# A change to a kernel

A Trainium2 kernel in raw Bass. Each change is traced through the code before it is run; then its result is given, and at the end why.

## The inputs

The reference program's inputs, by name, type and shape:

~~~text
x: float32 [8, 128, 256]
ctx_2048: float32 [8, 128, 256]
L0_xattn_encoding: float32 [2, 1, 1, 256, 8]
L0_xattn_Wq: float32 [128, 128]
L0_xattn_bq: float32 [128]
L0_xattn_Wk: float32 [128, 128]
L0_xattn_bk: float32 [128]
L0_xattn_Wv: float32 [128, 128]
L0_xattn_bv: float32 [128]
L0_xattn_Wm: float32 [128, 128]
L0_xattn_bm: float32 [128]
L0_ffn_gate_w: float32 [64, 256]
L0_ffn_w13: float32 [64, 256, 256]
L0_ffn_w2: float32 [64, 256, 128]
L1_ffn_router_w: float32 [16, 256]
L1_ffn_expert_bias: float32 [16]
L1_ffn_gate_proj: float32 [16, 256, 224]
L1_ffn_up_proj: float32 [16, 256, 224]
L1_ffn_down_proj: float32 [16, 224, 256]
~~~

## The kernel

This version passes the check below. Parts that the changes do not touch are left out, as marked.

~~~python
from contextlib import ExitStack
import numpy as np
import concourse.bass as bass
from concourse import mybir
P = 128
B = 8
D = 256
TOKENS = B * P
H = 16
HD = P // H
EPS = 1e-5
NEWTON = 3
GROUPS = ((0,), (1, 2), (3, 4, 5), (6, 7))
MOST = max(len(g) for g in GROUPS)
# ... lines 15 to 20 left out
DEEP = 4
ONES_PAIR = float(np.array([0x3F803F80], np.uint32).view(np.float32)[0])
VW = 32
F32 = mybir.dt.float32
BF16 = mybir.dt.bfloat16
I32 = mybir.dt.int32
# ... lines 27 to 30 left out
class Layer:
    def __init__(self, name, experts, chosen, inter, unroll):
        self.name, self.experts, self.chosen, self.inter, self.unroll = name, experts, chosen, inter, unroll
        self.chunks = -(-inter // P)
        self.width = inter // self.chunks
        self.lists = TOKENS // P
        self.columns = experts * self.lists
        most = TOKENS * chosen // P + experts - 1
        self.tiles = -(-most // unroll) * unroll
        self.least = TOKENS * chosen // P
        assert self.width * self.chunks == inter and self.tiles <= P
LAYER0 = Layer("l0_", 64, 8, 128, 8)
LAYER1 = Layer("l1_", 16, 4, 224, 6)
class Link:
    def __init__(self, engine, semaphore):
        self.engine, self.semaphore, self.count = engine, semaphore, 0
    def free(self, instruction):
        self.count += 1
        instruction.then_inc(self.semaphore, 1)
    def __call__(self, instruction):
        self.free(instruction)
        self.engine.wait_ge(self.semaphore, self.count)
class Space:
    def __init__(self, nc, stack, prefix):
        self.nc, self.stack, self.prefix = nc, stack, prefix
        self.semaphores = []
        stack.callback(self.clear)
    def sbuf(self, name, shape, dtype):
        return self.stack.enter_context(self.nc.sbuf_tensor(self.prefix + name, shape, dtype))
    def psum(self, name, shape, dtype=F32):
        return self.stack.enter_context(self.nc.psum_tensor(self.prefix + name, shape, dtype))
    def sem(self, name):
        self.semaphores.append(self.nc.alloc_semaphore(self.prefix + name))
        return self.semaphores[-1]
    def clear(self):
        if self.semaphores:
            self.nc.clear_and_free_semaphores(self.semaphores)
            self.nc.all_engine_barrier()
def span(group):
    return slice(group[0], group[-1] + 1)
class Norm:
    def __init__(self, nc, s, name, most):
# ... lines 73 to 79 stand in the diff
            link.free(nc.vector.bn_stats(self.stats[:, j, :], x[:, b, :]))
        link.engine.wait_ge(link.semaphore, link.count)
# ... lines 82 to 96 stand in the diff
class Operands:
    SLOTS = TERMS + PARTS
    FIRST, MIDDLE, LOW = slice(0, 7, 6), slice(3, 8, 4), slice(5, 9, 3)
    LOADS = PARTS + 1
    def __init__(self, s, parts_dram):
        self.parts_dram = parts_dram
        self.q = [s.sbuf(f"q_in{n}", [ROWS, H * D], BF16) for n in range(DEEP)]
        self.k = [s.sbuf(f"k_in{n}", [ROWS, H * D], BF16) for n in range(DEEP)]
        self.v = s.sbuf("v_in", [P, B, 2, H, VW], F32)
        self.parts = [s.sbuf(f"parts{n}", [P, self.SLOTS, D], BF16) for n in range(3)]
        self.stored = [s.sem(f"stored{n}") for n in range(3)]
        self.loaded = [s.sem(f"loaded{n}") for n in range(DEEP)]
        self.rows_set = s.sem("rows_set")
    def set_rows(self, nc, pool, n):
        nc.gpsimd.memset(self.k[n][0:TOP].bitcast(F32), 0.0)
        nc.gpsimd.memset(self.q[n][0:TOP].bitcast(F32), 0.0).then_inc(self.rows_set, 1)
        pool.wait_ge(self.rows_set, 2 * n + 1)
        nc.gpsimd.memset(self.k[n][TOP:ROWS].bitcast(F32), ONES_PAIR).then_inc(self.rows_set, 1)
# ... lines 115 to 120 stand in the diff
        row = 0
        for i in range(PARTS):
            m = PARTS - i
            k_from = self.parts_dram[b, TERMS:TERMS + m].rearrange("t (d h) n -> (t d) (h n)", h=H)
            engine.dma_start(self.k[n][row:row + m * HD, :], k_from).then_inc(self.loaded[n], 16)
            row += m * HD
def project_phase(nc, x, x_all, ctx, weights, biases, rotary, operands):
    parts_dram, parts, stored = operands.parts_dram, operands.parts, operands.stored
    with ExitStack() as stack:
        s = Space(nc, stack, "pj_")
        w = s.sbuf("w", [P, 4, P], F32)
        w_turned = s.sbuf("w_turned", [P, 2, P], F32)
        bias = s.sbuf("bias", [P, 7], F32)
# ... lines 134 to 140 left out
        full = [s.sbuf(f"full{n}", [P, 2, D], F32) for n in range(3)]
# ... lines 142 to 144 left out
        consts_loaded, link_v, x_loaded, c_loaded = (s.sem(n) for n in ("consts_loaded", "link_v", "x_loaded", "c_loaded"))
        first_x_loaded, first_c_loaded = s.sem("first_x_loaded"), s.sem("first_c_loaded")
        w_ready, normed, projected, roped = s.sem("w_ready"), s.sem("normed"), s.sem("projected"), s.sem("roped")
        summed, high_cut, rest_ready, mid_cut, low_cut = (
            s.sem(n) for n in ("summed", "high_cut", "rest_ready", "mid_cut", "low_cut"))
        ones_set, v_kept = s.sem("ones_set"), s.sem("v_kept")
        block = stack.enter_context(nc.Block())
        @block.sync
        def _(sp):
            sp.dma_start(x_all[:, 0, :], x[0]).then_inc(first_x_loaded, 16)
            sp.dma_start(w[:], weights).then_inc(consts_loaded, 16)
            sp.dma_start(c_in[:, 0, :], ctx[0]).then_inc(first_c_loaded, 16)
            sp.dma_start(bias[:], biases).then_inc(consts_loaded, 16)
            sp.dma_start(rot[:], rotary).then_inc(consts_loaded, 16)
            sp.dma_start(x_all[:, 1:, :], x[1:].rearrange("b p n -> p b n")).then_inc(x_loaded, 16)
            sp.dma_start(c_in[:, 1:, :], ctx[1:].rearrange("b p n -> p b n")).then_inc(c_loaded, 16)
            for b in range(B):
# ... lines 162 to 167 stand in the diff
            for b in range(B):
                n = b % 2
                if b >= 2:
                    pe.wait_ge(roped, b - 1)
                    pe.wait_ge(v_kept, b - 1)
                pe.wait_ge(normed, b + 1)
# ... lines 174 to 184 left out
        def _(dve):
# ... lines 186 to 189 left out
            for t in range(2):
                to = w_turned[:, t, :].rearrange("p (j s h) -> p j s h", s=2, h=H)
                of = w[:, t, :].rearrange("p (j s h) -> p j s h", s=2, h=H)
# ... lines 193 to 197 left out
            dve.wait_ge(normed, 1)
            norm(link, tuple(range(1, B)), x_all, x_norm, normed)
            for b in range(B):
# ... lines 201 to 213 left out
                nc.vector.tensor_tensor(full[b % 3][:], straight[:], turned[:], ALU.add).then_inc(summed, 1)
        @block.gpsimd
        def _(pool):
            def cut_low(b):
                n = b % 3
                pool.wait_ge(mid_cut, b + 1)
                nc.gpsimd.tensor_tensor(parts[n][:, Operands.LOW, :], rest[n][:], parts[n][:, Operands.MIDDLE, :],
                                        ALU.subtract).then_inc(low_cut, 1)
            for b in range(B):
                nc.gpsimd.memset(operands.v[:, b], 1.0).then_inc(ones_set, 1)
            for n in range(DEEP - 1):
                operands.set_rows(nc, pool, n)
            for b in range(B):
                n = b % 3
                pool.wait_ge(high_cut, b + 1)
                if b >= 3:
                    pool.wait_ge(low_cut, b - 2)
                nc.gpsimd.tensor_tensor(rest[n][:], full[n][:], parts[n][:, Operands.FIRST, :], ALU.subtract).then_inc(rest_ready, 1)
# ... lines 232 to 238 stand in the diff
                nc.scalar.activation(parts[b % 3][:, q_slot:q_slot + times, :], of[:, 0:1, :].broadcast_to([P, times, D]), ACT.Copy)
                return nc.scalar.activation(parts[b % 3][:, k_slot, :], of[:, 1, :], ACT.Copy)
            def cut_mid(b):
                act.wait_ge(rest_ready, b + 1)
                cut(b, rest[b % 3], TERMS - 3, 2, TERMS + 1).then_inc(mid_cut, 1)
            for b in range(B):
                n = b % 3
                act.wait_ge(ones_set, b + 1)
                act.wait_ge(projected, b + 1)
                nc.scalar.activation(operands.v[:, b, :, :, 0:HD], ps_v[b % 2][:].rearrange("p m (d h) -> p m h d", h=H),
                                     ACT.Copy).then_inc(v_kept, 1)
                act.wait_ge(summed, b + 1)
                if b >= 3:
                    act.wait_ge(stored[n], 16 * (b // 3))
# ... lines 253 to 263 stand in the diff
    LEAD = H + 4
    q_in, k_in, v_in, loaded = operands.q, operands.k, operands.v, operands.loaded
    with ExitStack() as stack:
        s = Space(nc, stack, "at_")
        top = s.sbuf("top", [P, 2 * H], F32)
        top_rest = s.sbuf("top_rest", [P, 2, 2 * HALF], F32)
# ... lines 270 to 280 left out
        zeros_set, tails_zeroed, link_g = s.sem("zeros_set"), s.sem("tails_zeroed"), s.sem("link_g")
        top_scored, top_found, parts_cut, rows_turned, rows_kept = (
            s.sem(n) for n in ("top_scored", "top_found", "parts_cut", "rows_turned", "rows_kept"))
        rows_placed = [s.sem(f"rows_placed{n}") for n in range(2)]
        scored, prob_ready, weighted, out_kept, link_v = (
            s.sem(n) for n in ("scored", "prob_ready", "weighted", "out_kept", "link_v"))
        stored = [s.sem(f"stored{n}") for n in range(2)]
        block = stack.enter_context(nc.Block())
        def columns(at, half=None):
            first = at % H * D + (half or 0) * P
            return slice(first, first + (D if half is None else P))
        @block.sync
        def _(sp):
            def place(hh):
                b, half = hh // 2, hh % 2
                sp.wait_ge(rows_kept, hh + 1)
                for i in range(PARTS):
# ... lines 298 to 305 stand in the diff
                if 2 * b + 3 < HALVES:
                    place(2 * b + 3)
                if b + DEEP < B:
                    sp.wait_ge(weighted, 4 * (b + 1))
                    operands.load(sp, b + DEEP)
                sp.wait_ge(out_kept, 2 * b + 2)
# ... lines 312 to 321 stand in the diff
            for hh in range(HALVES):
                half = hh % 2
                if hh >= 4:
                    for tail in tails:
                        share = -(-tail.shape[0] // (HALVES - 4))
                        first, end = (hh - 4) * share, min((hh - 3) * share, tail.shape[0])
# ... lines 328 to 334 left out
                tops = top[:, half * 2 * HALF:(half + 1) * 2 * HALF]
                part, rest = top_parts[:, half], top_rest[:, half]
                link(nc.gpsimd.tensor_scalar(top_cut[:], tops, -1.0, None, ALU.mult))
                link(nc.gpsimd.tensor_copy(part[:, 0, :], top_cut[:]))
                link(nc.gpsimd.tensor_tensor(rest, tops, part[:, 0, :], ALU.add))
# ... lines 340 to 342 left out
                nc.gpsimd.tensor_scalar(part[:, 2, :], rest, -1.0, None, ALU.mult).then_inc(parts_cut, 1)
            pool.wait_ge(tails_zeroed, 16 * pieces)
        @block.tensor
        def _(pe):
            def score_for_top(at):
                n = at // H % DEEP
                if at % H == 0:
                    pe.wait_ge(loaded[n], 16 * Operands.LOADS * (at // H // DEEP + 1))
# ... lines 351 to 356 left out
            def turn_tops(hh):
# ... lines 358 to 360 left out
                nc.tensor.transpose(ps_rows[0:PARTS * 2 * HALF, :], top_parts[:, hh % 2].rearrange("p i c -> p (i c)"),
                                    identity[:]).then_inc(rows_turned, 1)
# ... lines 363 to 372 left out
            def weigh(group, half):
                b, g = group // 4, group % 4
                if half == 0:
                    pe.wait_ge(prob_ready, 4 * group + 4)
# ... lines 377 to 408 left out
        def _(act):
# ... lines 410 to 414 left out
            def keep_out(pair):
                b = pair // 2
                act.wait_ge(weighted, 2 * pair + 2)
                if b >= 2:
                    act.wait_ge(stored[b % 2], 16 * (b // 2))
# ... lines 420 to 432 left out
class Kept:
    def __init__(self, s, layer):
        E, n = layer.experts, layer.name
        self.rank = s.sbuf(n + "rank", [P, B, E], F32)
        self.index = s.sbuf(n + "index", [P, B, 8], F32)
        self.weight = s.sbuf(n + "weight", [P, B, 8], F32)
        self.mask = s.sbuf(n + "mask", [P, B, E], BF16)
        self.row = s.sbuf(n + "row", [P, B, 8], I32)
        self.tile_column = s.sbuf(n + "tile_column", [1, P], I32)
        self.tile_expert = s.sbuf(n + "tile_expert", [1, P], I32)
        self.groups_between = s.sbuf(n + "groups_between", [1, 1], I32)
class Consts:
    def __init__(self, s):
        self.identity = s.sbuf("identity", [P, P], F32)
        self.earlier = s.sbuf("earlier", [P, P], BF16)
        self.ones = s.sbuf("ones", [P, P], BF16)
# ... lines 449 to 454 stand in the diff
        self.table, self.normed_dram = table, normed_dram
        E = layer.experts
        self.spare = 8 - layer.chosen
        self.norm = Norm(nc, s, "r_", MOST)
        self.x_norm = s.sbuf("r_norm", [P, B, D], F32)
        self.x_turned = [s.sbuf(f"r_turned_sb{n}", [P, 2, P], F32) for n in range(2)]
        self.logits = s.sbuf("r_logits", [P, MOST, E], F32)
        self.top = s.sbuf("r_top", [P, MOST], F32)
        self.expo = s.sbuf("r_expo", [P, MOST, E], F32)
        self.total = s.sbuf("r_total", [P, MOST], F32)
        self.share = s.sbuf("r_share", [P, MOST], F32)
        self.probs = s.sbuf("r_probs", [P, MOST, E + self.spare], F32)
        self.taken = s.sbuf("r_taken", [P, MOST, E + self.spare], F32)
        self.best = s.sbuf("r_best", [P, MOST, 8], F32)
        self.picks = s.sbuf("r_picks", [P, MOST, 8], F32)
        self.index = s.sbuf("r_index", [P, MOST, 8], U32)
        self.junk = s.sbuf("r_junk", [P, 8, E], F32)
        self.place = s.sbuf("r_place", [P, MOST, 8], F32)
        self.place_int = s.sbuf("r_place_int", [P, MOST, 8], I32)
        self.column = s.sbuf("r_column", [P, MOST, 8], I32)
        self.address = s.sbuf("r_address", [P, B, 8], I32)
        self.ps_turned = s.psum("r_ps_turned", [P, 2, P])
        narrow = s.psum("r_ps_narrow", [P, 2 * MOST + 1, E])
        self.ps_logits, self.ps_rank, self.ps_count = narrow[:, 0:MOST], narrow[:, MOST:2 * MOST], narrow[:, 2 * MOST]
        (self.normed, self.stored, self.turned, self.turned_kept, self.scored, self.logits_ready, self.expo_ready,
         self.mask_ready, self.ranked, self.rank_kept, self.places_ready, self.scattered) = (
            s.sem("r_" + n) for n in ("normed", "stored", "turned", "turned_kept", "scored", "logits_ready",
                                      "expo_ready", "mask_ready", "ranked", "rank_kept", "places_ready", "scattered"))
# ... lines 483 to 487 left out
    def dve_normalise(self, link, i, x):
        self.norm(link, GROUPS[i], x, self.x_norm, self.normed)
    def sp_store(self, sp, i):
        group = GROUPS[i]
        sp.wait_ge(self.normed, group[-1] + 1)
        sp.dma_start(self.normed_dram.rearrange("(b p) n -> p b n", p=P)[:, span(group), :],
                     self.x_norm[:, span(group), :]).then_inc(self.stored, 16)
    def sp_finish(self, sp):
        sp.wait_ge(self.stored, 16 * len(GROUPS))
    def pe_turn(self, pe, b):
        pe.wait_ge(self.normed, b + 1)
# ... lines 499 to 504 left out
    def act_keep_turned(self, act, b):
        act.wait_ge(self.turned, b + 1)
        if b >= 2:
            act.wait_ge(self.scored, b - 1)
        self.nc.scalar.activation(self.x_turned[b % 2][:], self.ps_turned[:], ACT.Copy).then_inc(self.turned_kept, 1)
# ... lines 510 to 517 left out
    def pe_turn_and_score(self, pe, i):
        group = GROUPS[i]
        self.pe_turn(pe, group[0])
        for b in group:
            if b != group[-1]:
                self.pe_turn(pe, b + 1)
            self.pe_score(pe, i, b)
    def dve_logits(self, dve, link, i):
        nc, n, E = self.nc, len(GROUPS[i]), self.layer.experts
        logits, top = self.logits[:, 0:n, :], self.top[:, 0:n]
        dve.wait_ge(self.scored, GROUPS[i][-1] + 1)
# ... lines 529 to 578 left out
    def dve_places(self, dve, link, i):
        nc, kept, layer, n, batches = self.nc, self.kept, self.layer, len(GROUPS[i]), span(GROUPS[i])
        place, place_int, column = self.place[:, 0:n, :], self.place_int[:, 0:n, :], self.column[:, 0:n, :]
        dve.wait_ge(self.ranked, i + 1)
        nc.vector.tensor_copy(kept.rank[:, batches, :], self.ps_rank[:, 0:n, :]).then_inc(self.rank_kept, 1)
# ... lines 584 to 592 left out
    def pool_scatter(self, pool, i):
        pool.wait_ge(self.places_ready, i + 1)
        for b in GROUPS[i]:
            for k in range(self.layer.chosen):
                to = bass.IndirectOffsetOnAxis(ap=self.address[:, b, k:k + 1], axis=0)
# ... lines 598 to 601 left out
def look_up(nc, link, layer, ramp, index, values, junk, found):
# ... lines 603 to 605 left out
    link.engine.wait_ge(link.semaphore, link.count)
def setup_phase(nc, consts, consts_f, token_numbers, tables):
    with ExitStack() as stack:
# ... lines 609 to 611 left out
        arrived, made, zeroed = s.sem("arrived"), s.sem("made"), s.sem("zeroed")
        block = stack.enter_context(nc.Block())
        @block.sync
        def _(sp):
# ... lines 616 to 618 left out
            for layer, table in tables:
                sp.dma_start(table.rearrange("(p c) a -> p (c a)", p=P), zeros[:, 0:layer.columns]).then_inc(zeroed, 16)
            sp.wait_ge(zeroed, 16 * len(tables))
        @block.vector
        def _(dve):
            nc.vector.memset(zeros[:], 0).then_inc(made, 1)
            dve.wait_ge(arrived, 32)
            nc.vector.tensor_copy(consts.identity[:], loaded[:, 0, :]).then_inc(made, 1)
            nc.vector.tensor_copy(consts.earlier[:], loaded[:, 1, :]).then_inc(made, 1)
            nc.vector.tensor_copy(consts.ramp[:], loaded[:, 2, :]).then_inc(made, 1)
            nc.vector.memset(consts.ones[:], 1.0).then_inc(made, 1)
            nc.vector.reduce_sum(consts.number[:], loaded[:, 1, :], AX_X).then_inc(made, 1)
# ... lines 631 to 721 stand in the diff
            def divide(b, j):
                dve.wait_ge(sums_turned, b + 1)
                sums = ps_sums[b % 2][:].rearrange("p a g (j v) -> p a g j v", v=VW)
# ... lines 725 to 734 stand in the diff
            def add(b):
# ... lines 736 to 759 stand in the diff
            for i in range(len(GROUPS)):
                routing.pool_scatter(pool, i)
            routing.pool_finish(pool)
def tiles_phase(nc, layer, consts, kept, table, normed_dram, up_dram, down_dram, rows_out):
    with ExitStack() as stack:
        s = Space(nc, stack, layer.name)
        E, U, C, W = layer.experts, layer.unroll, layer.chunks, layer.width
        lists = s.sbuf("lists", [P, layer.columns], I32)
        tile_column, tile_expert, groups_between = kept.tile_column, kept.tile_expert, kept.groups_between
        lists_loaded = s.sem("lists_loaded")
        up_w = [s.sbuf(f"up_w{u}", [P, 2, 2 * layer.inter], F32) for u in range(U)]
        down_w = [s.sbuf(f"down_w{u}", [W, C, D], F32) for u in range(U)]
        column = [s.sbuf(f"column{u}", [P, 1], I32) for u in range(U)]
        rows = [s.sbuf(f"rows{u}", [P, D], F32) for u in range(U)]
# ... lines 774 to 780 left out
        weights_loaded = [s.sem(f"weights_loaded{u}") for u in range(U)]
        gathered = [s.sem(f"gathered{u}") for u in range(U)]
        stored = [s.sem(f"stored{u}") for u in range(U)]
        column_copied, parted, turned, turned_kept, up_done, silu_done, inner_ready, down_done, out_kept = (
            s.sem(n) for n in ("column_copied", "parted", "turned", "turned_kept", "up_done", "silu_done",
# ... lines 786 to 790 left out
        def apart(engine):
            engine.sem_inc(parted, 1)
        @block.sync
        def _(sp):
            sp.dma_start(lists[:], table.rearrange("(p c) a -> p (c a)", p=P)).then_inc(lists_loaded, 16)
            last = groups(sp)
            def load(i, u):
                e = sp.value_load(tile_expert[0:1, bass.ds(i * U + u, 1)], min_val=0, max_val=E - 1)
                sp.dma_start(up_w[u][:], up_dram[bass.ds(e, 1)].rearrange("a p k n -> (a p) k n")).then_inc(weights_loaded[u], 16)
                sp.dma_start(down_w[u][:], down_dram[bass.ds(e, 1)].rearrange("a p k n -> (a p) k n")).then_inc(weights_loaded[u], 16)
# ... lines 801 to 825 left out
        def _(pe):
# ... lines 827 to 838 left out
            def up(i, u):
                pe.wait_ge(turned_kept, i * U + u + 1)
                pe.wait_ge(weights_loaded[u], i * 32 + 32)
# ... lines 842 to 865 left out
        def _(act):
            last = groups(act)
            def store(i, u):
                act.wait_ge(out_kept, i * U + u + 1)
                act.dma_start(rows_out[bass.ds(i * U + u, 1)].rearrange("a p n -> (a p) n"), out[u][:]).then_inc(stored[u], 16)
# ... lines 871 to 890 left out
            for u in range(U):
                act.wait_ge(stored[u], last * 16 + 32)
                apart(act)
        @block.vector
        def _(dve):
            last = groups(dve)
            for u in range(U):
                dve.sem_inc(stored[u], 16)
            def keep(i, u):
                dve.wait_ge(stored[u], i * 16 + 16)
                dve.wait_ge(down_done, i * U + u + 1)
                nc.vector.tensor_copy(out[u][:], ps_out[u % 2][:]).then_inc(out_kept, 1)
            def step(i, u, first=False):
# ... lines 904 to 906 left out
                nc.vector.tensor_tensor(inner[u % 2][:], silu[u % 2][:], ps_up[u % 2][:, 1, :], ALU.mult).then_inc(inner_ready, 1)
# ... lines 908 to 914 left out
class Plan:
    def __init__(self, nc, s, layer, consts, kept, routing):
        self.nc, self.layer, self.consts, self.kept, self.routing = nc, layer, consts, kept, routing
        E = layer.experts
        self.count = s.sbuf("p_count", [P, E], I32)
        self.tiles = s.sbuf("p_tiles", [P, E], F32)
        self.ends = [s.sbuf(f"p_ends{n}", [P, E], F32) for n in range(2)]
        self.first_row = s.sbuf("p_first_row", [P, E], F32)
        self.rank = s.sbuf("p_rank", [P, B, E], F32)
        self.junk = s.sbuf("p_junk", [P, 8, P], F32)
        self.groups = s.sbuf("p_groups", [P, P], F32)
        self.own = s.sbuf("p_own", [P, 8], F32)
        self.place = s.sbuf("p_place", [P, B, 8], F32)
        self.ps_count, self.ps_row = routing.ps_count, routing.ps_turned
        self.counted, self.own_ready, self.rows_ready = (s.sem("p_" + n) for n in ("counted", "own_ready", "rows_ready"))
    def pe_count(self, pe):
        pe.wait_ge(self.routing.rank_kept, len(GROUPS))
# ... lines 932 to 940 left out
    def dve_plan(self, dve, link):
        nc, layer, consts, kept = self.nc, self.layer, self.consts, self.kept
        E, U = layer.experts, layer.unroll
# ... lines 944 to 965 left out
        most = layer.tiles // U
# ... lines 967 to 980 left out
class Gather:
    DEEP = B
    def __init__(self, nc, s, layer, kept, rows_dram):
        self.nc, self.layer, self.kept = nc, layer, kept
        self.rows_dram = rows_dram.rearrange("t p n -> (t p) n")
        self.rows = [s.sbuf(f"g_rows{n}", [P, layer.chosen, D], F32) for n in range(self.DEEP)]
        self.gathered = [s.sem(f"g_gathered{n}") for n in range(self.DEEP)]
        self.summed = s.sem("g_summed")
    def pool_gather(self, pool, b):
        n = b % self.DEEP
        if b >= self.DEEP:
            pool.wait_ge(self.summed, b - self.DEEP + 1)
        for k in range(self.layer.chosen):
            of = bass.IndirectOffsetOnAxis(ap=self.kept.row[:, b, k:k + 1], axis=0)
            self.nc.gpsimd.indirect_dma_start(self.rows[n][:, k, :], None, self.rows_dram, of)\
                .then_inc(self.gathered[n], 16)
    def dve_sum(self, dve, link, b, x, out):
        nc, n, last = self.nc, b % self.DEEP, self.layer.chosen - 1
        dve.wait_ge(self.gathered[n], 16 * self.layer.chosen * (b // self.DEEP + 1))
# ... lines 1000 to 1005 left out
def features_phase(nc, consts, kept0, kept1, x_all, ctx, ctx_turned, rows_dram, gate_dram, gate_bias_dram, table, normed_dram):
    layer = LAYER1
    scale = 1.0 / float(np.sqrt(D))
    with ExitStack() as stack:
        s = Space(nc, stack, "ft_")
        gate = s.sbuf("gate", [P, 2, layer.experts], F32)
# ... lines 1012 to 1026 left out
        routing = Routing(nc, s, layer, kept1, consts, gate, gate_bias, table, normed_dram)
        plan = Plan(nc, s, layer, consts, kept1, routing)
        inputs_loaded, link_v = s.sem("inputs_loaded"), s.sem("link_v")
        normed, scored, top_known, expo_ready, vals_ready, attended, x_ready = (
            s.sem(n) for n in ("normed", "scored", "top_known", "expo_ready", "vals_ready", "attended", "x_ready"))
        block = stack.enter_context(nc.Block())
        STEPS = range(len(GROUPS) + 1)
        def of(i):
            return list(enumerate(GROUPS[i])) if i < len(GROUPS) else []
        @block.sync
        def _(sp):
            sp.dma_start(keys[:], ctx.rearrange("b p n -> p b n")).then_inc(inputs_loaded, 16)
            sp.dma_start(vals[:], ctx_turned.rearrange("b p k n -> p b k n")).then_inc(inputs_loaded, 16)
            sp.dma_start(gate[:], gate_dram).then_inc(inputs_loaded, 16)
# ... lines 1041 to 1052 left out
        def _(pe):
            pe.wait_ge(inputs_loaded, 64)
            for i in STEPS:
                for j, b in of(i):
                    pe.wait_ge(normed, b + 1)
# ... lines 1058 to 1064 left out
                for j, b in of(i):
                    pe.wait_ge(vals_ready, b + 1)
                    if b >= 2:
                        pe.wait_ge(x_ready, b - 1)
                    for c in range(2):
                        op = nc.tensor.matmul(ps_out[b % 2][:], vals_shared[:, j, c, :], expo[:, j, c, :], start=c == 0, stop=c == 1)
                    op.then_inc(attended, 1)
# ... lines 1072 to 1076 left out
        def _(act):
            for i in STEPS:
                if i >= 1:
                    routing.act_exponentials(act, i - 1)
                for j, b in of(i):
                    act.wait_ge(top_known, b + 1)
                    if i >= 1:
                        act.wait_ge(attended, b - j)
# ... lines 1085 to 1091 left out
        def _(dve):
            link = Link(dve, link_v)
            routing.dve_start(link)
            for i in STEPS:
                for j, b in of(i):
                    gather.dve_sum(dve, link, b, x_all[:, b, :], x_sum[:, b, :])
                if of(i):
                    dve.wait_ge(gather.summed, GROUPS[i][-1] + 1)
# ... lines 1100 to 1104 left out
                for j, b in of(i):
                    dve.wait_ge(scored, b + 1)
                    link(nc.vector.reduce_max(top[:, j, :], ps_scores[j][:], AX_X))
                    nc.vector.tensor_scalar(minus_top[:, j, :], top[:, j, :], -scale, None, ALU.mult).then_inc(top_known, 1)
# ... lines 1109 to 1118 left out
                for j, b in of(i):
                    dve.wait_ge(attended, b + 1)
                    nc.vector.tensor_tensor(x_all[:, b, :], x_sum[:, b, :], ps_out[b % 2][:], ALU.add).then_inc(x_ready, 1)
                if of(i):
                    dve.wait_ge(x_ready, GROUPS[i][-1] + 1)
                    routing.dve_normalise(link, i, x_all)
            plan.dve_plan(dve, link)
def last_phase(nc, kept, x_all, rows_dram, out):
    with ExitStack() as stack:
# ... lines 1128 to 1130 left out
        link_v, stored = s.sem("link_v"), s.sem("stored")
        block = stack.enter_context(nc.Block())
        @block.sync
        def _(sp):
            for b in range(B):
                sp.wait_ge(gather.summed, b + 1)
                sp.dma_start(out[b], x_sum[:, b, :]).then_inc(stored, 16)
            sp.wait_ge(stored, 16 * B)
# ... lines 1139 to 1143 left out
        def _(dve):
            link = Link(dve, link_v)
            for b in range(B):
                gather.dve_sum(dve, link, b, x_all[:, b, :], x_sum[:, b, :])
def two_layers(nc, x, ctx, ctx_turned, consts_f, token_numbers, weights, biases, rotary, gate0, up0, down0,
# ... lines 1149 to 1151 left out
    parts_dram = scratch("parts", [B, Operands.SLOTS, P, D], BF16)
    attended = scratch("attended", [B, P, 4, D])
    normed = [scratch(f"normed{n}", [TOKENS, D]) for n in range(2)]
    tables = [scratch(f"table{n}", [P * layer.columns, 1], I32) for n, layer in enumerate((LAYER0, LAYER1))]
    rows = [scratch(f"rows{n}", [layer.tiles, P, D]) for n, layer in enumerate((LAYER0, LAYER1))]
    with ExitStack() as stack:
        s = Space(nc, stack, "")
# ... lines 1159 to 1170 stand in the diff
        last_phase(nc, kept1, x_all, rows[1], out)
def laid_out(x, ctx_2048, L0_xattn_encoding, L0_xattn_Wq, L0_xattn_bq, L0_xattn_Wk, L0_xattn_bk, L0_xattn_Wv,
             L0_xattn_bv, L0_xattn_Wm, L0_xattn_bm, L0_ffn_gate_w, L0_ffn_w13, L0_ffn_w2, L1_ffn_router_w,
             L1_ffn_expert_bias, L1_ffn_gate_proj, L1_ffn_up_proj, L1_ffn_down_proj):
    at = np.arange(P)
    identity = np.eye(P, dtype=np.float32)
# ... lines 1177 to 1181 left out
    rotary = np.repeat(L0_xattn_encoding[:, 0, 0].transpose(2, 0, 1), H, axis=0)
# ... lines 1183 to 1217 left out
~~~

## The check

Each version is built for the chip and then run in the instruction-level simulator with its race detector on. The run must end, and the outputs must be finite and agree with the reference within bounds. A version can fail by a data race, a semaphore race, a deadlock, NaN or inf, wrong values, a read of memory that it has not written, or a refusal by the build. The simulator fills memory that was never written with NaN and refuses most reads of bytes that still belong to an earlier tile.

## Change 1, to the kernel above

~~~diff
--- before.py
+++ after.py
@@ -73,7 +73,7 @@
         self.nc = nc
         self.stats = s.sbuf(name + "stats", [P, most, 6], F32)
         self.mean_var = s.sbuf(name + "mean_var", [P, most, 2], F32)
-        self.root = s.sbuf(name + "root", [P, 2, most], F32)
+        self.root = s.sbuf(name + "root", [P, 4, most], F32)
     def __call__(self, link, group, x, x_norm, normed):
         nc, n = self.nc, len(group)
         for j, b in enumerate(group):
@@ -82,15 +82,16 @@
         for j in range(n):
             link.free(nc.vector.bn_aggr(self.mean_var[:, j, :], self.stats[:, j, :]))
         link.engine.wait_ge(link.semaphore, link.count)
-        variance, root, work = self.mean_var[:, 0:n, 1], self.root[:, 0, 0:n], self.root[:, 1, 0:n]
-        link(nc.vector.tensor_scalar(variance, variance, EPS, None, ALU.add))
-        link(nc.vector.tensor_scalar(work.bitcast(I32), variance.bitcast(I32), 1, None, ALU.logical_shift_right))
+        variance = self.mean_var[:, 0:n, 1]
+        root, work, half, full = (self.root[:, k, 0:n] for k in range(4))
+        link.free(nc.vector.tensor_scalar(half, variance, EPS, -0.5, ALU.add, ALU.mult))
+        link(nc.vector.tensor_scalar(full, variance, EPS, None, ALU.add))
+        link(nc.vector.tensor_scalar(work.bitcast(I32), full.bitcast(I32), 1, None, ALU.logical_shift_right))
         link(nc.vector.tensor_scalar(root.bitcast(I32), work.bitcast(I32), -1.0, float(0x5F3759DF), ALU.mult, ALU.add))
         for _ in range(NEWTON):
             link(nc.vector.tensor_tensor(work, root, root, ALU.mult))
-            link(nc.vector.tensor_tensor(work, work, variance, ALU.mult))
-            link(nc.vector.tensor_scalar(work, work, -0.5, 1.5, ALU.mult, ALU.add))
-            link(nc.vector.tensor_tensor(root, root, work, ALU.mult))
+            link(nc.vector.tensor_tensor(work, work, half, ALU.mult))
+            link(nc.vector.scalar_tensor_tensor(root, work, 1.5, root, ALU.add, ALU.mult))
         for j, b in enumerate(group):
             nc.vector.tensor_scalar(x_norm[:, b, :], x[:, b, :], self.mean_var[:, j, 0:1], self.root[:, 0, j:j + 1],
                                     ALU.subtract, ALU.mult).then_inc(normed, 1)
@@ -115,6 +116,8 @@
         pool.wait_ge(self.rows_set, 2 * n + 2)
     def load(self, engine, b):
         n = b % DEEP
+        if b < DEEP:
+            engine.wait_ge(self.rows_set, 2 * (b + 1))
         engine.wait_ge(self.stored[b % 3], 16 * (b // 3 + 1))
         q_from = self.parts_dram[b, 0:TERMS].rearrange("t (d h) n -> (t d) (h n)", h=H)
         engine.dma_start(self.q[n][0:STACK, :], q_from).then_inc(self.loaded[n], 16)
@@ -162,6 +165,8 @@
                 n = b % 3
                 sp.wait_ge(low_cut, b + 1)
                 sp.dma_start(parts_dram[b].rearrange("t p n -> p t n"), parts[n][:]).then_inc(stored[n], 16)
+                if 2 <= b < DEEP + 1:
+                    operands.load(sp, b - 2)
         @block.tensor
         def _(pe):
             pe.wait_ge(w_ready, 1)
@@ -232,7 +237,6 @@
                 if b >= 1:
                     cut_low(b - 1)
             cut_low(B - 1)
-            operands.set_rows(nc, pool, DEEP - 1)
         @block.scalar
         def _(act):
             def cut(b, of, q_slot, times, k_slot):
@@ -253,11 +257,8 @@
                 cut(b, full[n], 0, 3, TERMS).then_inc(high_cut, 1)
                 if b >= 1:
                     cut_mid(b - 1)
-                if 4 <= b < B - 1:
-                    act.wait_ge(operands.rows_set, 2 * (b - 3))
-                    operands.load(act, b - 4)
             cut_mid(B - 1)
-def attend_phase(nc, identity, operands, attended, tails):
+def attend_phase(nc, identity, operands, attended, tails, inputs):
     scale = 1.0 / float(np.sqrt(HD))
     HALF = H // 2
     HALVES = 2 * B
@@ -298,8 +299,7 @@
                     to = q_in[b % DEEP][TOP + i:TOP + i + 1, half * HALF * D:(half + 1) * HALF * D]
                     sp.dma_start(to.rearrange("a (r n) -> a r n", n=P),
                                  top_rows[half][i * 2 * HALF:(i + 1) * 2 * HALF, :]).then_inc(rows_placed[half], 16)
-            for b in range(B - 5, DEEP):
-                operands.load(sp, b)
+            operands.load(sp, DEEP - 1)
             for hh in range(3):
                 place(hh)
             for b in range(B):
@@ -312,10 +312,16 @@
                 sp.dma_start(attended[b], out[b % 2][:]).then_inc(stored[b % 2], 16)
                 if 2 * b + 4 < HALVES:
                     place(2 * b + 4)
+                if b == 1:
+                    inputs.load_weights(sp)
+                if 2 <= b < 2 + inputs.SUMS:
+                    sp.wait_ge(stored[b % 2], 16 * (b // 2))
+                    inputs.load_sums(sp, b - 2)
             for n in range(2):
                 sp.wait_ge(stored[n], 16 * (B // 2))
         @block.gpsimd
         def _(pool):
+            operands.set_rows(nc, pool, DEEP - 1)
             nc.gpsimd.memset(zeros[:], 0.0).then_inc(zeros_set, 1)
             pool.wait_ge(zeros_set, 1)
             link, pieces = Link(pool, link_g), 0
@@ -449,6 +455,22 @@
         self.ramp = s.sbuf("ramp", [P, P], F32)
         self.number = s.sbuf("number", [P, 1], F32)
         self.token = s.sbuf("token", [P, B], I32)
+class MergeInputs:
+    SUMS = 3
+    def __init__(self, s, attended, weights, biases, gate):
+        self.attended, self.weights, self.biases, self.gate_dram = attended, weights, biases, gate
+        self.w = s.sbuf("w", [P, P], F32)
+        self.bias = s.sbuf("bias", [P, 7], F32)
+        self.gate = s.sbuf("gate", [P, 2, LAYER0.experts], F32)
+        self.sums = [s.sbuf(f"sums_in{n}", [P, 4, D], F32) for n in range(self.SUMS)]
+        self.weights_loaded = s.sem("weights_loaded")
+        self.sums_loaded = [s.sem(f"sums_loaded{n}") for n in range(self.SUMS)]
+    def load_weights(self, sp):
+        sp.dma_start(self.w[:], self.weights[:, 3, :]).then_inc(self.weights_loaded, 16)
+        sp.dma_start(self.bias[:], self.biases).then_inc(self.weights_loaded, 16)
+        sp.dma_start(self.gate[:], self.gate_dram).then_inc(self.weights_loaded, 16)
+    def load_sums(self, sp, b):
+        sp.dma_start(self.sums[b % self.SUMS][:], self.attended[b]).then_inc(self.sums_loaded[b % self.SUMS], 16)
 class Routing:
     def __init__(self, nc, s, layer, kept, consts, gate, gate_bias, table, normed_dram):
         self.nc, self.layer, self.kept, self.consts, self.gate, self.gate_bias = nc, layer, kept, consts, gate, gate_bias
@@ -631,91 +653,86 @@
             dve.wait_ge(made, 6)
             nc.vector.tensor_scalar(consts.number[:], consts.number[:], -1.0, float(P - 1), ALU.mult, ALU.add).then_inc(made, 1)
             dve.wait_ge(made, 7)
-def merge_phase(nc, consts, kept, x_all, weights, biases, attended, gate_dram, table, normed_dram):
-    layer = LAYER0
+def merge_phase(nc, consts, kept, x_all, inputs, table, normed_dram):
+    layer, w, bias, sums_in = LAYER0, inputs.w, inputs.bias, inputs.sums
     with ExitStack() as stack:
         s = Space(nc, stack, "mg_")
-        w = s.sbuf("w", [P, P], F32)
-        bias = s.sbuf("bias", [P, 7], F32)
-        gate = s.sbuf("gate", [P, 2, layer.experts], F32)
-        sums_in = [s.sbuf(f"sums_in{n}", [P, 4, D], F32) for n in range(3)]
         share = s.sbuf("share", [P, MOST, 2, 4, 4], F32)
-        heads = [s.sbuf(f"heads{n}", [P, 2, P], F32) for n in range(2)]
-        merged = [s.sbuf(f"merged{n}", [P, D], F32) for n in range(2)]
+        heads = [s.sbuf(f"heads{n}", [P, 2, P], F32) for n in range(MOST)]
+        merged = [s.sbuf(f"merged{n}", [P, D], F32) for n in range(MOST)]
         ps_sums = [s.psum(f"ps_sums{n}", [P, 2, 4, P]) for n in range(2)]
         ps_heads = s.psum("ps_heads", [P, 2, P])
         ps_merged = s.psum("ps_merged", [P, D])
-        routing = Routing(nc, s, layer, kept, consts, gate, None, table, normed_dram)
+        routing = Routing(nc, s, layer, kept, consts, inputs.gate, None, table, normed_dram)
         plan = Plan(nc, s, layer, consts, kept, routing)
-        weights_loaded, link_v = s.sem("weights_loaded"), s.sem("link_v")
-        in_loaded = [s.sem(f"in_loaded{n}") for n in range(3)]
+        link_v = s.sem("link_v")
         sums_turned, heads_ready, heads_turned, heads_kept, merged_ready, x_ready = (
             s.sem(n) for n in ("sums_turned", "heads_ready", "heads_turned", "heads_kept", "merged_ready", "x_ready"))
         block = stack.enter_context(nc.Block())
+        def of(i):
+            return GROUPS[i] if 0 <= i < len(GROUPS) else ()
         @block.sync
         def _(sp):
-            def load(b):
-                if b >= 3:
-                    sp.wait_ge(sums_turned, b - 2)
-                sp.dma_start(sums_in[b % 3][:], attended[b]).then_inc(in_loaded[b % 3], 16)
-            load(0)
-            sp.dma_start(w[:], weights[:, 3, :]).then_inc(weights_loaded, 16)
-            sp.dma_start(bias[:], biases).then_inc(weights_loaded, 16)
-            sp.dma_start(gate[:], gate_dram).then_inc(weights_loaded, 16)
-            load(1)
-            for b in range(2, B):
-                load(b)
+            for b in range(inputs.SUMS, B):
+                sp.wait_ge(sums_turned, b - inputs.SUMS + 1)
+                inputs.load_sums(sp, b)
             for i in range(len(GROUPS)):
                 routing.sp_store(sp, i)
             routing.sp_finish(sp)
         @block.tensor
         def _(pe):
             def turn_sums(b):
-                pe.wait_ge(in_loaded[b % 3], 16 * (b // 3 + 1))
+                n = b % inputs.SUMS
+                pe.wait_ge(inputs.sums_loaded[n], 16 * (b // inputs.SUMS + 1))
                 if b >= 2:
                     pe.wait_ge(heads_ready, b - 1)
                 for half in range(2):
                     for g in range(4):
-                        last = nc.tensor.transpose(ps_sums[b % 2][:, half, g, :],
-                                                   sums_in[b % 3][:, g, half * P:(half + 1) * P], consts.identity[:])
+                        last = nc.tensor.transpose(ps_sums[b % 2][:, half, g, :], sums_in[n][:, g, half * P:(half + 1) * P],
+                                                   consts.identity[:])
                 last.then_inc(sums_turned, 1)
-            pe.wait_ge(weights_loaded, 48)
+            def turn_heads(b):
+                pe.wait_ge(heads_ready, b + 1)
+                if b >= 1:
+                    pe.wait_ge(heads_kept, b)
+                for half in range(2):
+                    last = nc.tensor.transpose(ps_heads[:, half, :], heads[b % MOST][:, half, :], consts.identity[:])
+                last.then_inc(heads_turned, 1)
+            def merge(b):
+                pe.wait_ge(heads_kept, b + 1)
+                if b >= 1:
+                    pe.wait_ge(x_ready, b)
+                nc.tensor.matmul(ps_merged[:], w[:], merged[b % MOST][:], start=True, stop=True).then_inc(merged_ready, 1)
+            pe.wait_ge(inputs.weights_loaded, 48)
             turn_sums(0)
             turn_sums(1)
             for i in range(len(GROUPS) + 1):
-                for b in GROUPS[i] if i < len(GROUPS) else ():
-                    pe.wait_ge(heads_ready, b + 1)
-                    if b >= 1:
-                        pe.wait_ge(heads_kept, b)
-                    for half in range(2):
-                        last = nc.tensor.transpose(ps_heads[:, half, :], heads[b % 2][:, half, :], consts.identity[:])
-                    last.then_inc(heads_turned, 1)
+                for b in of(i):
+                    turn_heads(b)
                     if b + 2 < B:
                         turn_sums(b + 2)
-                    pe.wait_ge(heads_kept, b + 1)
-                    if b >= 1:
-                        pe.wait_ge(x_ready, b)
-                    nc.tensor.matmul(ps_merged[:], w[:], merged[b % 2][:], start=True, stop=True).then_inc(merged_ready, 1)
+                if i >= 1:
+                    routing.pe_turn_and_score(pe, i - 1)
+                for b in of(i):
+                    merge(b)
                 if i >= 1:
                     routing.pe_rank(pe, i - 1)
-                if i < len(GROUPS):
-                    routing.pe_turn_and_score(pe, i)
             plan.pe_count(pe)
             plan.pe_rows(pe)
         @block.scalar
         def _(act):
-            act.wait_ge(weights_loaded, 48)
+            act.wait_ge(inputs.weights_loaded, 48)
             for i in range(len(GROUPS) + 1):
-                for b in GROUPS[i] if i < len(GROUPS) else ():
+                for b in of(i):
                     act.wait_ge(heads_turned, b + 1)
-                    if b >= 2:
-                        act.wait_ge(merged_ready, b - 1)
-                    nc.scalar.activation(merged[b % 2][:], ps_heads[:].rearrange("p a n -> p (a n)"), ACT.Identity,
+                    if b >= MOST:
+                        act.wait_ge(merged_ready, b - MOST + 1)
+                    nc.scalar.activation(merged[b % MOST][:], ps_heads[:].rearrange("p a n -> p (a n)"), ACT.Identity,
                                          bias=bias[:, 2:3]).then_inc(heads_kept, 1)
+                for b in of(i - 1):
+                    routing.act_keep_turned(act, b)
                 if i >= 1:
                     routing.act_exponentials(act, i - 1)
-                for b in GROUPS[i] if i < len(GROUPS) else ():
-                    routing.act_keep_turned(act, b)
         @block.vector
         def _(dve):
             link = Link(dve, link_v)
@@ -725,10 +742,10 @@
                 for half in range(2):
                     link.free(nc.vector.reciprocal(share[:, j, half], sums[:, half, :, :, HD]))
                 dve.wait_ge(link_v, link.count)
-                if b >= 2:
-                    dve.wait_ge(heads_turned, b - 1)
+                if b >= MOST:
+                    dve.wait_ge(heads_turned, b - MOST + 1)
                 for half in range(2):
-                    to = heads[b % 2][:, half, :].rearrange("p (d g j) -> p g j d", g=4, j=4)
+                    to = heads[b % MOST][:, half, :].rearrange("p (d g j) -> p g j d", g=4, j=4)
                     last = nc.vector.tensor_tensor(to, sums[:, half, :, :, 0:HD],
                                                    share[:, j, half].unsqueeze(3).broadcast_to([P, 4, 4, HD]), ALU.mult)
                 last.then_inc(heads_ready, 1)
@@ -736,24 +753,22 @@
                 dve.wait_ge(merged_ready, b + 1)
                 nc.vector.scalar_tensor_tensor(x_all[:, b, :], ps_merged[:], bias[:, 3:4], x_all[:, b, :],
                                                ALU.add, ALU.add).then_inc(x_ready, 1)
-            dve.wait_ge(weights_loaded, 48)
+            dve.wait_ge(inputs.weights_loaded, 48)
             routing.dve_start(link)
             for i in range(len(GROUPS) + 1):
-                group = GROUPS[i] if i < len(GROUPS) else ()
-                for j, b in enumerate(group):
+                for j, b in enumerate(of(i)):
                     divide(b, j)
-                    if j >= 1:
-                        add(b - 1)
                 if i >= 1:
                     routing.dve_logits(dve, link, i - 1)
-                if group:
-                    add(group[-1])
-                    dve.wait_ge(x_ready, group[-1] + 1)
+                for b in of(i):
+                    add(b)
                 if i >= 1:
                     routing.dve_choose(dve, link, i - 1)
+                if of(i):
+                    dve.wait_ge(x_ready, GROUPS[i][-1] + 1)
+                    routing.dve_normalise(link, i, x_all)
+                if i >= 1:
                     routing.dve_places(dve, link, i - 1)
-                if group:
-                    routing.dve_normalise(link, i, x_all)
             plan.dve_plan(dve, link)
         @block.gpsimd
         def _(pool):
@@ -1159,12 +1174,14 @@
         consts, kept0, kept1 = Consts(s), Kept(s, LAYER0), Kept(s, LAYER1)
         setup_phase(nc, consts, consts_f, token_numbers, [(LAYER0, tables[0]), (LAYER1, tables[1])])
         x_all = s.sbuf("x_all", [P, B, D], F32)
-        with ExitStack() as attention:
-            operands = Operands(Space(nc, attention, "op_"), parts_dram)
-            project_phase(nc, x, x_all, ctx, weights, biases, rotary, operands)
-            attend_phase(nc, consts.identity, operands, attended,
-                         [to[layer.least:] for layer, to in zip((LAYER0, LAYER1), rows)])
-        merge_phase(nc, consts, kept0, x_all, weights, biases, attended, gate0, tables[0], normed[0])
+        with ExitStack() as merging:
+            inputs = MergeInputs(Space(nc, merging, "mi_"), attended, weights, biases, gate0)
+            with ExitStack() as attention:
+                operands = Operands(Space(nc, attention, "op_"), parts_dram)
+                project_phase(nc, x, x_all, ctx, weights, biases, rotary, operands)
+                attend_phase(nc, consts.identity, operands, attended,
+                             [to[layer.least:] for layer, to in zip((LAYER0, LAYER1), rows)], inputs)
+            merge_phase(nc, consts, kept0, x_all, inputs, tables[0], normed[0])
         tiles_phase(nc, LAYER0, consts, kept0, tables[0], normed[0], up0, down0, rows[0])
         features_phase(nc, consts, kept0, kept1, x_all, ctx, ctx_turned, rows[0], gate1, gate1_bias, tables[1], normed[1])
         tiles_phase(nc, LAYER1, consts, kept1, tables[1], normed[1], up1, down1, rows[1])
~~~

### Trace

1. The hunks in order.
- Norm: `root` grows to four rows; `half` and `full` are new; the Newton step is fused.
- `Operands.load`: a wait on `rows_set` for b < 4.
- Project: loads 0..2 move from ACT to SP; `set_rows(3)` leaves Pool.
- Attend: SP does only `load(3)` up front; Pool does `set_rows(3)`; SP gains `load_weights` and `load_sums`, with a wait on `stored`.
- `MergeInputs`: w, bias, gate, three sums buffers and four semaphores.
- Merge: `heads` and `merged` go from 2 to 3 buffers; PE, ACT and DVE are reordered, and normalise now precedes `dve_places`.
- Top level: a `merging` stack around `attention`.

2. Norm arithmetic. half = -0.5(v+eps), full = v+eps. The loop gives work = r·r, then work·half = -0.5·v·r², then root = (work + 1.5)·root, which equals the old r·(1.5 - 0.5·v·r²). `link.free` counts half and the next `link` waits on the total, so both writes have landed before `work` and the loop read them. `x_norm` still reads `self.root[:, 0, j:j + 1]`, row k=0. Output and in1 of the fused op are the same elements in SBUF, read before written. Operand forms match the `scalar_tensor_tensor` in `add`. Values agree.

3. Could the next Norm call overwrite root while the last x_norm reads it? In merge, `normalise(i+1)` follows `add` of group i+1, which needs `merged_ready`. PE issues those matmuls after `pe_turn_and_score(i)`, whose turns wait on normed for every b of group i. The chain orders them.

4. Rows and loads. Pool sets n=0,1,2 in project, bringing rows_set to 6. SP at b=2,3,4 calls load(0),(1),(2), waiting for 2, 4, 6. Load(0) waits stored[0] ≥ 16 with only store 0 issued; store 3 comes later on SP, so no other increment can meet it. Loads 1 and 2 are alike. Load(3) in attend waits rows_set ≥ 8, from Pool's first work there, and stored[0] ≥ 32. Stores 0, 3, 6 share stored[0]; is 32 reachable by partial counts of 3 and 6? ACT waited `16 * (b // 3)` = 32 before cutting b=6, so store 3 was complete before store 6 was issued. Nothing in Pool's early memsets waits on SP, so no cycle arises.

5. The added wait in attend: after issuing attended[b], SP waits stored[b%2] ≥ 16·(b//2) for b=2,3,4: 16, 16, 32. The Trainium skill's DMA page warns that two DMAs in flight on one semaphore may fill a count together. At b=2 DMA 2 was just issued on stored[0]. Before that SP waited out_kept ≥ 6, and `keep_out` waits stored[0] ≥ 16 before it can produce that. DMA 0 had therefore landed before DMA 2 began. b=4 has the same chain at 32. Reads of attended[0], [1], [2] are ordered.

6. MergeInputs lifetime. The three sums buffers are each loaded once in attend. Merge SP loads b=3..7 after sums_turned ≥ b-2, so load(3) follows PE's reading of buffer 0, and PE had waited sums_loaded[0] ≥ 16. attended[3..7] are covered by SP's closing waits of 64 on both stored semaphores. weights_loaded reaches 48, awaited by PE, ACT and DVE. Inner exit frees only `op_` and clears its semaphores; the `mi_` ones survive. Growth is 512+28+512+12288 bytes, about 13 KiB per partition, during attention; visible `op_` is about 110 KiB, and the attend total cannot be formed because lines 270 to 280 are left out.

7. Merge, first trips. PE: sums 0,1; heads 0, sums 2, merge 0. Then heads 1, sums 3, heads 2, sums 4, score(0), merge 1, 2, rank(0). DVE: divide 0, add 0, normalise(0); divide 1, 2, logits(0), add 1, 2, choose(0), normalise(1), places(0). ACT: keep heads 1, 2, keep_turned(0), exponentials(0). Each wait is served earlier: scored 1 needs ACT's turned copy, which needs heads already turned and PE's turn of batch 0, which follows normalise(0).

8. Middle trip, i=2. divide(5) waits heads_turned ≥ 3, done in i=1, and sums_turned ≥ 6, which PE gives after turn_heads(3). ACT's b=5 waits merged_ready ≥ 3, from merge(2) in i=1. merge(3) waits x_ready ≥ 3. No cycle. Last trip: i=4 has an empty group; PE scores group 3 after rank(2), and DVE logits(3) follows. ps_merged has one reader at a time through x_ready.

9. PSUM. ps_logits and ps_rank are both in `narrow`, 7·64·4 = 1792 bytes, one bank. The PSUM page of the Trainium skill makes TensorE writes and VectorE reads of one bank and quadrant a collision at any address. Formerly normed for group i came after places(i-1). Can score(i) now meet the ps_rank copy of places(i-1)? For i=1 and 2, PE first runs turn_heads of the following group, whose heads_ready comes from DVE after places(i-1). Closed there.

10. For i=3, score(3) runs at PE's step 4 with no heads before it. normed ≥ 7 precedes places(2), so printed waits alone do not order that copy before score(3). The deciding lines are 510 to 517, `pe_score`, left out. `rank_kept` exists and is awaited by `pe_count` for that same bank, but whether `pe_score` waits on it is not shown. Were it awaited as rank_kept ≥ i, there would be no deadlock, since places(2) needs only rank(2), earlier on PE.

11. Other routing orders: PE still runs score0, rank0, score1, rank1; ACT still keep0, exp0, keep1. DVE's share buffer is reused in divide(1) only after add(0) saw merged_ready 1, hence heads_ready 1. heads[b%3] and merged[b%3] are guarded at b-2.

12. Weighing. No certain fault is met on any printed line. The riskiest new access is score(3) against the ps_rank copy of places(2), a possible bank conflict that rests on an unseen line; the added attended[0] read is closed by `act.wait_ge(stored[b % 2], 16 * (b // 2))`. The forecast is a pass, with a bank race as the main alternative and SBUF space a lesser one.

Verdict before the run: it passes the check (chance of passing: 69 in 100).

### Result

The version passed the check.

## Why change 1 passed

A near version deadlocked:

~~~text
DeadlockException: Deadlock detected!
simulate(): machine quiescent with 23 timeline(s) still parked — deadlock:
  core 0 I-2890: parked on SemWait { wait: SyncWait { sync_type: semaphore, id: 104, ant_name: Some("mg_r_normed"), wait_mode: sem_ge_imm, wait_value: Some(6), wait_reg: None }, receive_overhead_ns: 0 }
  core 0 I-3020: parked on SemWait { wait: SyncWait { sync_type: semaphore, id: 107, ant_name: Some("mg_r_turned_kept"), wait_mode: sem_ge_imm, wait_value: Some(2), wait_reg: None }, receive_overhead_ns: 29 }
[cut]
~~~

From that version to this one:

~~~diff
--- before.py
+++ after.py
@@ -660,5 +660,5 @@
         share = s.sbuf("share", [P, MOST, 2, 4, 4], F32)
         heads = [s.sbuf(f"heads{n}", [P, 2, P], F32) for n in range(MOST)]
-        merged = [s.sbuf(f"merged{n}", [P, D], F32) for n in range(2)]
+        merged = [s.sbuf(f"merged{n}", [P, D], F32) for n in range(MOST)]
         ps_sums = [s.psum(f"ps_sums{n}", [P, 2, 4, P]) for n in range(2)]
         ps_heads = s.psum("ps_heads", [P, 2, P])
@@ -703,5 +703,5 @@
                 if b >= 1:
                     pe.wait_ge(x_ready, b)
-                nc.tensor.matmul(ps_merged[:], w[:], merged[b % 2][:], start=True, stop=True).then_inc(merged_ready, 1)
+                nc.tensor.matmul(ps_merged[:], w[:], merged[b % MOST][:], start=True, stop=True).then_inc(merged_ready, 1)
             pe.wait_ge(inputs.weights_loaded, 48)
             turn_sums(0)
@@ -726,7 +726,7 @@
                 for b in of(i):
                     act.wait_ge(heads_turned, b + 1)
-                    if b >= 2:
-                        act.wait_ge(merged_ready, b - 1)
-                    nc.scalar.activation(merged[b % 2][:], ps_heads[:].rearrange("p a n -> p (a n)"), ACT.Identity,
+                    if b >= MOST:
+                        act.wait_ge(merged_ready, b - MOST + 1)
+                    nc.scalar.activation(merged[b % MOST][:], ps_heads[:].rearrange("p a n -> p (a n)"), ACT.Identity,
                                          bias=bias[:, 2:3]).then_inc(heads_kept, 1)
                 for b in of(i - 1):
~~~

The easiest place to break is ACT's third head copy in the trip over `(3, 4, 5)`. ACT runs all the copies of that group before `act_keep_turned` for group `(1, 2)`. PE runs `pe_turn_and_score` for `(1, 2)` before `merge(3)`.

In the near version b=5 waited `merged_ready` ≥ b - 1 = 4, which only `merge(3)` gives. PE could not reach `merge(3)`: I-3020 is parked on `mg_r_turned_kept` ≥ 2, the copy of batch 1. ACT issues that copy only after b=5, so the cycle closes. I-2890 on `mg_r_normed` ≥ 6 fits `sp_store` of group 2. It is a follower: in that trip DVE stops in `dve_logits` for group `(1, 2)`, at `dve.wait_ge(self.scored, GROUPS[i][-1] + 1)`, before `add(3)` and the normalise of group 2. The cut message does not print ACT's wait, so that edge comes from the code.

Now `act.wait_ge(merged_ready, b - MOST + 1)` asks for 3 at b=5. `merge(2)` gave that one trip earlier. Trip 3 asks for 4 and 5, given by `merge(3)` and `merge(4)` in trip 2. The third `merged` buffer makes the weaker wait safe, because batch 5 reuses the buffer of batch 2, which `merge(2)` has read. The deciding rule comes from the code: each queue takes its waits in program order, so a copy that precedes the score's inputs may not wait on a merge that follows the score.

The trace in hindsight. The forecast was right. Step 8 decided it: "ACT's b=5 waits merged_ready ≥ 3, from merge(2) in i=1", exactly the wait that was 4 in the near version.

Step 2 is false in "Operand forms match the `scalar_tensor_tensor` in `add`": Norm passes the immediate 1.5 and SBUF inputs, while `add` passes the column `bias[:, 3:4]` and takes `ps_merged[:]` from PSUM. The build and the run settle that form.

Steps 9 and 10 leave `score(3)` against the `ps_rank` copy of `places(2)` open on the omitted `pe_score`. No race was reported in the simulator; the chip is not run. Step 6's unformed SBUF total is settled by the build.

To carry over. When a score stage is moved ahead of a group's merges on one engine while another engine copies the whole group before feeding that score, evaluate the buffer-reuse wait at the last member of the largest group. The increment that it needs must come from before the moved stage.
